# Tighter ordering of the routing chain, slot computation, token scatter and result write-back in a mixture-of-experts FFN kernel

A Trainium2 kernel in raw Bass, reviewed for correctness before it was run.

## The reference

~~~python
import numpy as np
import jax
import jax.numpy as jnp
def _softmax(x, axis=-1):
    return jax.nn.softmax(x, axis=axis)
def _gelu(x):
    return jax.nn.gelu(x, approximate=True)
def _silu(x):
    return jax.nn.silu(x)
def _sigmoid(x):
    return jax.nn.sigmoid(x)
def _layernorm(x, axis=-1, eps=1e-05):
    m = jnp.mean(x, axis=axis, keepdims=True)
    v = jnp.var(x, axis=axis, keepdims=True)
    return (x - m) / jnp.sqrt(v + eps)
def _scatter_add(tgt, idx, src, axis=0):
    return tgt.at[idx].add(src)
def _segment_sum(src, seg, n):
    return jax.ops.segment_sum(src, seg, n)
kernel_name = 'mk_adaln_ffn_d1_seqx_r8_3508ba'
def setup_inputs(seed: int=0):
    np.random.seed(seed)
    _w = jnp.asarray
    def _rec_inputs():
        import jax
        import jax.numpy as jnp
        _rk = jax.random.key(seed)
        x = -7.109e-05 + 0.9999 * jax.random.normal(jax.random.fold_in(_rk, 1), (32, 32, 256), jnp.float32)
        _lenS = 32 - jax.random.randint(jax.random.fold_in(_rk, 7), (32,), 0, max(1, 32 // 4) + 1, jnp.int32)
        _lenS2 = 32 - jax.random.randint(jax.random.fold_in(_rk, 8), (32,), 0, max(1, 32 // 4) + 1, jnp.int32)
        itok_B_1_198 = jax.random.randint(jax.random.fold_in(_rk, 11), (32,), 1, 199, jnp.int32)
        return (x, itok_B_1_198)
    x, itok_B_1_198 = _rec_inputs()
    def _L0_cond_setup():
        import jax, jax.numpy as jnp
        import numpy as np
        B, C, T = (128, 32, 256)
        S, D = (200, 32)
        key = jax.random.key(seed)
        k1, k2, k3 = jax.random.split(key, 3)
        x = jax.random.normal(k1, (B, C, T), dtype=jnp.float32)
        conditions = jax.random.randint(k2, (B,), 0, S, dtype=jnp.int64)
        weights = jax.random.normal(k3, (S, C, D), dtype=jnp.float32) / jnp.sqrt(jnp.float32(C))
        return {'x': x, 'conditions': conditions, 'weights': weights}
    _L0_cond_all = _L0_cond_setup()
    _L0_cond_in = {k: v for k, v in _L0_cond_all.items() if k in ('weights',)}
    del _L0_cond_all
    def _L0_ffn_setup():
        import jax, jax.numpy as jnp
        import numpy as np
        TOP_K = 4
        key = jax.random.key(seed)
        ks = jax.random.split(key, 8)
        B, S, D, E, H, HS = (2, 256, 256, 16, 128, 512)
        scaled = lambda k, shape, fan: jax.random.normal(k, shape, jnp.float32) * fan ** (-0.5)
        return {'x': jax.random.normal(ks[0], (B, S, D), jnp.float32), 'w_router': scaled(ks[1], (D, E), D), 'we1': scaled(ks[2], (E, D, H), D), 'we3': scaled(ks[3], (E, D, H), D), 'we2': scaled(ks[4], (E, H, D), H), 'ws1': scaled(ks[5], (D, HS), D), 'ws3': scaled(ks[6], (D, HS), D), 'ws2': scaled(ks[7], (HS, D), HS)}
    _L0_ffn_all = _L0_ffn_setup()
    _L0_ffn_in = {k: v for k, v in _L0_ffn_all.items() if k in ('w_router', 'we1', 'we3', 'we2', 'ws1', 'ws3', 'ws2')}
    del _L0_ffn_all
    return {'x': x, 'itok_B_1_198': itok_B_1_198, 'L0_cond_weights': _L0_cond_in['weights'], 'L0_ffn_w_router': _L0_ffn_in['w_router'], 'L0_ffn_we1': _L0_ffn_in['we1'], 'L0_ffn_we3': _L0_ffn_in['we3'], 'L0_ffn_we2': _L0_ffn_in['we2'], 'L0_ffn_ws1': _L0_ffn_in['ws1'], 'L0_ffn_ws3': _L0_ffn_in['ws3'], 'L0_ffn_ws2': _L0_ffn_in['ws2']}
def reference(x, itok_B_1_198, L0_cond_weights, L0_ffn_w_router, L0_ffn_we1, L0_ffn_we3, L0_ffn_we2, L0_ffn_ws1, L0_ffn_ws3, L0_ffn_ws2):
    import jax
    import jax.numpy as jnp
    def _L0_cond_ref(x, conditions, weights):
        import jax, jax.numpy as jnp
        import numpy as np
        B, C, T = (128, 32, 256)
        S, D = (200, 32)
        w = weights[conditions]
        return jnp.einsum('bct,bcd->bdt', x, w)
    def _L0_ffn_ref(x, w_router, we1, we3, we2, ws1, ws3, ws2):
        import jax, jax.numpy as jnp
        import numpy as np
        TOP_K = 4
        B, S, D = x.shape
        T = B * S
        E = w_router.shape[1]
        xt = x.reshape(T, D)
        probs = jax.nn.softmax(xt @ w_router, axis=-1)
        top_w, top_i = jax.lax.top_k(probs, TOP_K)
        top_w = top_w / jnp.sum(top_w, axis=-1, keepdims=True)
        cw = jnp.zeros((T, E), xt.dtype).at[jnp.arange(T)[:, None], top_i].add(top_w)
        g = jax.nn.silu(jnp.einsum('td,edh->teh', xt, we1)) * jnp.einsum('td,edh->teh', xt, we3)
        g = g * cw[:, :, None]
        moe_out = jnp.einsum('teh,ehd->td', g, we2)
        shared = jax.nn.silu(xt @ ws1) * (xt @ ws3) @ ws2
        k = TOP_K
        out = shared / (k + 1) + moe_out * (k / (k + 1))
        return out.reshape(B, S, D)
    x = x + _L0_ffn_ref(_L0_cond_ref(x, itok_B_1_198, L0_cond_weights), L0_ffn_w_router, L0_ffn_we1, L0_ffn_we3, L0_ffn_we2, L0_ffn_ws1, L0_ffn_ws3, L0_ffn_ws2)
    return x
_drawn_inputs = setup_inputs
def setup_inputs(seed=0):
    import zlib
    import numpy as np
    out = dict(_drawn_inputs(seed))
    spreads = {}
    factors = {}
    for name, (base, spread) in spreads.items():
        noise = np.random.default_rng([zlib.crc32(name.encode()), seed]).standard_normal(out[name].shape)
        drawn = base * np.exp(spread * noise) if base else spread * noise
        out[name] = jnp.asarray(drawn.astype(out[name].dtype))
    for name, factor in factors.items():
        out[name] = (out[name] * factor).astype(out[name].dtype)
    return out
~~~

## The kernel before

This version passed the check below.

Parts that the change does not touch are left out, as marked.

~~~python
from contextlib import ExitStack
import numpy as np
import concourse.bass as bass
from concourse import mybir
ALU = mybir.AluOpType
ACT = mybir.ActivationFunctionType
AX = mybir.AxisListType
F32 = mybir.dt.float32
BF16 = mybir.dt.bfloat16
F32R = mybir.dt.float32r
I32 = mybir.dt.int32
U32 = mybir.dt.uint32
P = 128
TOP_K = 4
def adaln_ffn(nc, x, itok, cond_w, w_router, we1, we3, we2, ws1, ws3, ws2, out):
    B, C, D = x.shape
    E, _, H = we1.shape
    HS = ws1.shape[1]
    T = B * C
    KD = D // P
    TT = T // P
    Q = P // C
    HALF = T // 2
    TH = HALF // P
    NSH = HS // H
    UNITS = NSH + E
    WC = 2 * KD * H + D
    RAW = 4
    LEAD = 2
    STAY_WARM = 7
    ROUNDED = [1, 1, 1, 2, 2, 2, 2, 3]
    AMID = [0, 1, 1, 1, 1, 1, 1, 1]
    BEHIND = [0, 0, 0, 1, 1, 1, 1, 0]
    LAST = 3
    POOL_E = 2
    WARM = 8
    TILES = T * TOP_K // P
    ITEMS = TILES + E - 1
    PAIRS = (ITEMS + 1) // 2
    ITEMS_UP = 2 * PAIRS
    XW = D + 2
    RESULTS = T * TOP_K
    KEY = 2 * RESULTS
    RING = 4
    LAG = 2
    assert POOL_E + sum(ROUNDED) == E and POOL_E + sum(AMID) + sum(BEHIND) + LAST == E
    assert NSH == RAW and E % RAW == 0 and H == P and D == 2 * H and HALF == 512 and TH == 4
    with ExitStack() as ctx:
        def sb(name, shape, dt=F32):
            return ctx.enter_context(nc.sbuf_tensor(name, shape, dt))
        def sem(name):
            return ctx.enter_context(nc.semaphore(name))
        sent = nc.dram_tensor("sent", [RESULTS, XW], F32).ap()
        result = nc.dram_tensor("result", [RESULTS, D], F32).ap()
# ... lines 55 to 64 left out
        y_row = rows[:, :].rearrange("p (c t w) -> p c t w", c=2, w=XW)
        where_i = sb("where_i", [P, TT, TOP_K], I32)
        where = sb("where", [P, TT, TOP_K])
        key = sb("key", [P, TT, TOP_K])
        wr = sb("wr", [P, KD, E])
        wr_pair = sb("wr_pair", [P, KD, 2, E], F32R)
# ... lines 71 to 74 left out
        w_lo = sb("w_lo", [P, E, WC], F32R)
        back_in = w_lo[:, :, :].rearrange("p e n -> p (e n)")[:, 0:TT * TOP_K * D].bitcast(F32).rearrange("p (t k d) -> p t k d", t=TT, k=TOP_K)
        sil = sb("sil", [P, 2, HALF])
        g = sb("g", [P, 2, HALF])
        g_hi = sb("g_hi", [P, 2, HALF], F32R)
        g_lo = sb("g_lo", [P, 2, HALF], F32R)
        xt = sb("xt", [P, RING, 2, XW])
        yo = sb("yo", [P, RING, 2, D])
        warm = yo[:, 0, :, :].rearrange("p i d -> p (i d)")
        dest_i = sb("dest_i", [P, PAIRS, 2], I32)
        lg = sb("lg", [P, TT, E])
# ... lines 86 to 88 left out
        prec = sb("prec", [P, TT])
        top_v = sb("top_v", [P, TT, 8])
        top_i = sb("top_i", [P, TT, 8], U32)
        top_f = sb("top_f", [P, TT, TOP_K])
        top_w = sb("top_w", [P, TT, TOP_K])
        top_s = sb("top_s", [P, TT])
        top_r = sb("top_r", [P, TT])
        iota_i = sb("iota_i", [P, E], I32)
        iota_e = sb("iota_e", [P, E])
        pick = sb("pick", [P, TT, TOP_K, E])
        picked = sb("picked", [P, TT, TOP_K, E])
        mask = sb("mask", [P, TT, E], BF16)
        tri = sb("tri", [P, P], BF16)
        ones = sb("ones", [P, P], BF16)
        tri_e = sb("tri_e", [P, E, E])
        count = sb("count", [P, E])
        before_e = sb("before_e", [P, E, E])
        base_e = sb("base_e", [P, E])
        end_e = sb("end_e", [P, E])
        span_i = sb("span_i", [P, 2, E], I32)
# ... lines 109 to 113 left out
        stride = sb("stride", [P, E])
        slot_te = sb("slot_te", [P, TT, E])
        slot_i = sb("slot_i", [P, TT, TOP_K], I32)
        item_i = sb("item_i", [P, ITEMS_UP], I32)
        item = sb("item", [P, ITEMS_UP])
# ... lines 119 to 121 left out
        item_t = sb("item_t", [P, ITEMS_UP])
        row_w = sb("row_w", [P, RING, 2])
        item_e_i = sb("item_e_i", [1, PAIRS + 1, 4], I32)
        item_t_i = sb("item_t_i", [1, ITEMS_UP], I32)
        gate_ps = [ctx.enter_context(nc.psum_tensor(f"gate_ps{h}", [P, HALF], F32)) for h in range(2)]
        up_ps = [ctx.enter_context(nc.psum_tensor(f"up_ps{h}", [P, HALF], F32)) for h in range(2)]
        down_ps = [[ctx.enter_context(nc.psum_tensor(f"down_ps{h}{j}", [P, HALF], F32)) for j in range(2)]
# ... lines 129 to 133 left out
        row_ps = [down_ps[0][0], down_ps[0][1], gate_ps[1], up_ps[1]]
        xt_ps, gu_ps, out_ps = ([b[:, :].rearrange("p (i d) -> p i d", i=2) for b in banks] for banks in (gate_ps, up_ps, down_ps[1]))
        gt_ps = [b[:, 0:2 * P].rearrange("p (i d) -> p i d", i=2) for b in down_ps[0]]
        tx = [y[:, :, 0:HALF].rearrange("p b (i d) -> p b i d", i=2) for y in (y_hi, y_lo)]
# ... lines 138 to 159 left out
        key_done = sem("key_done")
        route = sem("route")
        exp_in = sem("exp_in")
        exp_done = sem("exp_done")
        mask_done = sem("mask_done")
        rank_done = sem("rank_done")
        slot_done = sem("slot_done")
        items_done = sem("items_done")
        token_sent = [sem(f"token_sent{k}") for k in range(TOP_K)]
        w_in = [sem(f"w_in{k}") for k in range(RAW)]
        lead_hi = sem("lead_hi")
# ... lines 171 to 195 left out
        t_down = sem("t_down")
        t_out = sem("t_out")
        result_out = [sem(f"result_out{r}") for r in range(RING)]
        back = [sem(f"back{t}") for t in range(TT)]
# ... lines 200 to 211 left out
        def of(w, e, a, b):
            return w[:, bass.ds(e, 1), a:b].rearrange("p a n -> p (a n)")
        def spread(v, n):
            return v.rearrange("p (a b) -> p a b", b=1).to_broadcast((v.shape[0], v.shape[1], n))
        def repeat(v, n):
            return v.rearrange("p (b a) -> p b a", b=1).to_broadcast((v.shape[0], n, v.shape[1]))
        START = LAG + RING
        LOOPS = (PAIRS - START) // RING
        def rounds(eng, body):
            def at(q, r):
                def pair(d):
                    a, b = (q, r - d) if r >= d else (q - 1, r - d + RING)
                    if isinstance(q, int) and not 0 <= RING * a + b < PAIRS:
                        return None
                    return a, b
                body(pair)
            for i in range(START):
                at(i // RING, i % RING)
            with eng.Fori(0, LOOPS) as m:
                for u in range(RING):
                    at(m + (START + u) // RING, (START + u) % RING)
# ... lines 233 to 236 left out
        def halves(n):
            return 1 if ITEMS % 2 and isinstance(n, int) and n == PAIRS - 1 else 2
        def reused(pair):
            return not isinstance(pair[0], int) or pair[0] > 0
        block = ctx.enter_context(nc.Block())
        @block.sync
        def _(sp):
            sp.dma_start(itok_all[:, :], itok.rearrange("(a b) -> a b", a=1).to_broadcast((P, B))).then_inc(itok_in, 16)
            for h in range(2):
                sp.dma_start(acc[:, TH * h:TH * h + TH, :], x_tiles[:, TH * h:TH * h + TH, :]).then_inc(x_in[h], 16)
            def load(k, s1, s3, s2):
                for m, s in enumerate((s1, s3)):
                    dst = w_raw[:, k, 0:2 * KD * H].rearrange("p (k m h) -> p k m h", k=KD, m=2)[:, :, m, :]
                    sp.dma_start(dst, s).then_inc(w_in[k], 16)
                sp.dma_start(w2(w_raw, k), s2).then_inc(w_in[k], 16)
            def load_expert(k, e):
                s1, s3 = (w.rearrange("e (k p) h -> e p k h", p=P)[bass.ds(e, 1)]
                          .rearrange("e p k h -> (e p) k h") for w in (we1, we3))
                load(k, s1, s3, we2[bass.ds(e, 1)].rearrange("e h d -> (e h) d"))
            for k in range(NSH):
                s1, s3 = (w.rearrange("(k p) (s h) -> s p k h", p=P, h=H)[k] for w in (ws1, ws3))
                load(k, s1, s3, ws2[k * H:(k + 1) * H, :])
            for k in range(RAW):
                if k < LEAD:
                    sp.wait_ge(lead_split, k + 1)
                else:
                    sp.wait_ge(pool_split, k - LEAD + 1)
                load_expert(k, k)
            for k in range(POOL_E):
                sp.wait_ge(pool_split, NSH - LEAD + k + 1)
                load_expert(k, RAW + k)
            for k in range(POOL_E, RAW):
                sp.wait_ge(late_split, k - POOL_E + 1)
                load_expert(k, RAW + k)
            with sp.Fori(2, E // RAW) as i:
                for k in range(RAW):
                    sp.wait_ge(late_split, (i - 1) * RAW + k - POOL_E + 1)
                    load_expert(k, i * RAW + k)
            for k in range(TOP_K):
                sp.wait_ge(token_sent[k], 16 * TT)
            sp.wait_ge(items_done, 5)
            loads = []
            def load_tiles(n):
                registers = [sp.alloc_register(f"tile{len(loads)}_{i}") for i in range(2)]
                loads.append(n)
                sp.load(registers, item_t_i[0:1, bass.ds(2 * n, 2)])
                return [sp.snap(r, donate=True, min_val=0, max_val=TILES - 1) for r in registers]
            def load_pair(pair):
                t = pair(0)
                if t is None:
                    return
                tiles = load_tiles(number(t))
                if reused(t):
                    sp.wait_ge(t_dest, number(t) - RING + 1)
                for i in range(2):
                    src = sent.rearrange("(t p) w -> t p w", p=P)[bass.ds(tiles[i], 1)].rearrange("t p w -> (t p) w")
                    sp.dma_start(xt[:, t[1], i, :], src).then_inc(xt_in[t[1]], 16)
            rounds(sp, load_pair)
            for r in range(RING):
                sp.wait_ge(result_out[r], 16 * sum(halves(n) for n in range(r, PAIRS, RING)))
            for t in range(TT):
                src = result.rearrange("(t p k) d -> t p (k d)", p=P, k=TOP_K)[t]
                sp.dma_start(back_in[:, t, :, :].rearrange("p k d -> p (k d)"), src).then_inc(back[t], 16)
        @block.gpsimd
        def _(pool):
            pool.iota(chan_i[:, :], pattern=[[-C, Q]], base=0, channel_multiplier=1).then_inc(iota_done, 1)
            pool.iota(iota_i[:, :], pattern=[[1, E]], base=0, channel_multiplier=0).then_inc(const_done, 1)
            pool.iota(item_i[:, :], pattern=[[1, ITEMS_UP]], base=0, channel_multiplier=0).then_inc(const_done, 1)
            pool.iota(where_i[:, :, :], pattern=[[TOP_K * P, TT], [1, TOP_K]], base=0, channel_multiplier=TOP_K).then_inc(const_done, 1)
            pool.memset(ident[:, :], 1.0).then_inc(const_done, 1)
            pool.memset(tri[:, :], 1.0).then_inc(const_done, 1)
            pool.memset(tri_e[:, :, :], 1.0).then_inc(const_done, 1)
            pool.memset(ones[:, :], 1.0).then_inc(const_done, 1)
            pool.wait_ge(const_done, 7)
            pool.affine_select(out=ident[:, :], in_=ident[:, :], compare_op=ALU.is_equal, fill=0.0, base=0,
                               pattern=[[-1, P]], channel_multiplier=1).then_inc(const_done, 1)
            pool.affine_select(out=tri[:, :], in_=tri[:, :], compare_op=ALU.is_gt, fill=0.0, base=0,
# ... lines 314 to 317 left out
            for t in range(TT):
                pool.indirect_dma_start(
                    cond_g[:, t, :], None, cond_rows,
                    bass.IndirectOffsetOnAxis(ap=gather_idx[:, t:t + 1], axis=0),
                ).then_inc(gathered[t // TH], 16)
            pool.wait_ge(zeroed, 2)
            zeros = xt[:, :, :, :].rearrange("p r i w -> p (r i w)")[:, 0:WC]
            for n in range(NSH - LEAD + POOL_E):
                k, use, slot = (n + LEAD, 1, w_slot(n + LEAD)) if n < NSH - LEAD else (n + LEAD - NSH, 2, n + LEAD - NSH)
                pool.wait_ge(w_in[k], 48 * use)
                pool.tensor_tensor(w_hi[:, slot, :], w_raw[:, k, :], zeros, ALU.add).then_inc(pool_hi, 1)
                pool.wait_ge(pool_hi, n + 1)
                pool.tensor_tensor(w_lo[:, slot, :], w_raw[:, k, :], w_hi[:, slot, :].bitcast(F32), ALU.subtract).then_inc(pool_split, 1)
            pool.wait_ge(key_done, 2)
            pool.wait_ge(row_out, 8)
            pool.wait_ge(slot_done, 1)
            for k in range(TOP_K):
                if k >= 2:
                    pool.wait_ge(token_sent[k - 2], 16 * TT)
                    pool.tensor_copy(y_row[:, k % 2, :, D].bitcast(I32), key[:, :, k]).then_inc(key_done, 1)
                    pool.tensor_copy(y_row[:, k % 2, :, D + 1], top_w[:, :, k]).then_inc(key_done, 1)
                    pool.wait_ge(key_done, 2 * k)
                for t in range(TT):
                    pool.indirect_dma_start(
                        sent, bass.IndirectOffsetOnAxis(ap=slot_i[:, t, k:k + 1], axis=0),
                        y_row[:, k % 2, t, :], None,
                    ).then_inc(token_sent[k], 16)
            for n in range(PAIRS):
                r = n % RING
                pool.wait_ge(t_dest, n + 1)
                pool.wait_ge(t_out, n + 1)
                for i in range(halves(n)):
                    pool.indirect_dma_start(
                        result, bass.IndirectOffsetOnAxis(ap=dest_i[:, n, i:i + 1], axis=0),
                        yo[:, r, i, :], None, bounds_check=RESULTS - 1, oob_is_err=False,
                    ).then_inc(result_out[r], 16)
        @block.scalar
        def _(act):
            act.dma_start(wr[:, :, :], w_router.rearrange("(k p) e -> p k e", p=P)).then_inc(wr_in, 16)
            act.wait_ge(wr_in, 16)
            act.activation(wr_pair[:, :, 0, :], wr[:, :, :], ACT.Copy).then_inc(wr_hi_done, 1)
            def lead(k):
                act.wait_ge(w_in[k], 48)
                act.activation(w_hi[:, w_slot(k), :], w_raw[:, k, :], ACT.Copy).then_inc(lead_hi, 1)
            lead(0)
            lead(1)
            for h in range(2):
                for k in range(KD):
                    act.wait_ge(cond_done, KD * h + k + 1)
                    act.activation(y_hi[:, k, h * HALF:(h + 1) * HALF], y_ps[h][k][:, :], ACT.Copy).then_inc(y_hi_done, 1)
            for h in range(2):
                act.wait_ge(lgt_done, h + 1)
                act.activation(lgt[:, h * HALF:(h + 1) * HALF], lgt_ps[h], ACT.Copy).then_inc(lgt_out, 1)
            def copy_rows(j):
                act.wait_ge(row_done, j + 1)
                for c in range(2):
                    act.activation(y_row[:, c, 2 * j:2 * j + 2, 0:D], row_ps[j][:, :].rearrange("p (i d) -> p i d", i=2), ACT.Copy).then_inc(row_out, 1)
            copy_rows(0)
            act.wait_ge(exp_in, 1)
# ... lines 377 to 379 left out
            def late(e):
                act.wait_ge(w_in[e % RAW], 48 * (e // RAW + 2))
                if e >= w_slot(0):
                    act.wait_ge(down_done, 2 * (e - w_slot(0) + 1))
                act.activation(w_hi[:, e, :], w_raw[:, e % RAW, :], ACT.Copy).then_inc(late_hi, 1)
            for s in range(2 * NSH):
                h = s % 2
# ... lines 387 to 391 left out
                if s >= 2:
                    act.wait_ge(down_done, s - 1)
                act.activation(g_hi[:, h, :], g[:, h, :], ACT.Copy).then_inc(g_hi_done, 1)
                first = POOL_E + sum(ROUNDED[:s])
                for e in range(first, first + ROUNDED[s]):
                    late(e)
            def pair_round(pair):
                if t := pair(2):
                    n, b, m = number(t), t[1] % 2, halves(number(t))
                    act.wait_ge(t_g_turned, n + 1)
                    act.activation(tg[0][:, b, 0:m, :], gt_ps[b][:, 0:m, :], ACT.Copy).then_inc(t_g_hi, 1)
                if t := pair(0):
                    n, b, m = number(t), t[1] % 2, halves(number(t))
                    act.wait_ge(t_turned, n + 1)
                    act.activation(tx[0][:, b, 0:m, :], xt_ps[b][:, 0:m, :], ACT.Copy).then_inc(t_x_hi, 1)
                if t := pair(1):
                    n, b, m = number(t), t[1] % 2, halves(number(t))
                    act.wait_ge(t_gate_up, n + 1)
                    act.activation(t_sil[:, b, 0:m, :], gu_ps[b][:, 0:m, 0:H], ACT.Silu).then_inc(t_silu, 1)
                if t := pair(2):
                    n, m = number(t), halves(number(t))
                    if reused(t):
                        act.wait_ge(result_out[t[1]], 32 * t[0])
                    act.wait_ge(t_down, n + 1)
                    act.wait_ge(t_weight, n + 1)
                    for i in range(m):
                        ins = act.activation(yo[:, t[1], i, :], out_ps[t[1] % 2][:, i, :], ACT.Copy, scale=row_w[:, t[1], i:i + 1])
                    ins.then_inc(t_out, 1)
            act.wait_ge(late_split, E - POOL_E)
            rounds(act, pair_round)
            for t in range(TT):
                act.wait_ge(combined, 3 * t + 3)
                act.dma_start(out_tiles[:, t, :], acc[:, t, :]).then_inc(out_done, 16)
            act.wait_ge(out_done, 16 * TT)
        @block.vector
        def _(dve):
            dve.memset(warm, 0.0).then_inc(warm_ready, 1)
            dve.wait_ge(iota_done, 1)
            dve.tensor_copy(chan[:, :], chan_i[:, :]).then_inc(route, 1)
            dve.wait_ge(route, 1)
            dve.wait_ge(itok_in, 16)
            for q in range(Q):
                r = slice(q * C, (q + 1) * C)
                dve.tensor_scalar(gather_idx[r, :], itok_all[r, q::Q], float(C), chan[r, q:q + 1], ALU.mult, ALU.add).then_inc(idx_done, 1)
            dve.memset(cond_bd[:, :, :], 0.0).then_inc(zeroed, 1)
            dve.memset(xt[:, :, :, :], 0.0).then_inc(zeroed, 1)
            dve.memset(item_e_i[:, :, :], 0).then_inc(zeroed, 1)
            dve.wait_ge(wr_hi_done, 1)
            dve.tensor_tensor(wr_pair[:, :, 1, :], wr[:, :, :], wr_pair[:, :, 0, :].bitcast(F32), ALU.subtract).then_inc(wr_lo_done, 1)
            dve.wait_ge(zeroed, 3)
            def block_diagonal(h):
                dve.wait_ge(gathered[h], 16 * TH)
                for q in range(Q):
                    r = slice(q * C, (q + 1) * C)
                    t = slice(TH * h, TH * h + TH)
                    dve.tensor_copy(cond_bd[r, t, r], cond_g[r, t, :]).then_inc(bd_done, 1)
            def rest_of_lead(k):
# ... lines 449 to 454 left out
            for h in range(2):
                for k in range(KD):
                    dve.wait_ge(y_hi_done, KD * h + k + 1)
                    r = slice(h * HALF, (h + 1) * HALF)
                    dve.tensor_tensor(y_lo[:, k, r], y_ps[h][k][:, :], y_hi[:, k, r].bitcast(F32), ALU.subtract).then_inc(y_lo_done, 1)
            def gated(s):
# ... lines 461 to 463 left out
                if s >= 2:
                    dve.wait_ge(g_hi_done, s - 1)
                    dve.wait_ge(g_lo_done, s - 1)
                dve.tensor_tensor(g[:, h, :], sil[:, h, :], up_ps[h][:, :], ALU.mult).then_inc(g_done, 1)
            done = [1]
            def step(ins):
                done[0] += 1
                ins.then_inc(route, 1)
            def chain(ins):
                step(ins)
                dve.wait_ge(route, done[0])
            dve.wait_ge(const_done, 10)
            step(dve.tensor_copy(iota_e[:, :], iota_i[:, :]))
            step(dve.tensor_copy(where[:, :, :], where_i[:, :, :]))
            step(dve.tensor_copy(item[:, :], item_i[:, :]))
            dve.wait_ge(lg_done, 1)
            lg_v = lg_ps[:, 0:TT * 2 * E].rearrange("p (t m e) -> p t m e", e=E, m=2)
            chain(dve.tensor_reduce(lg[:, :, :], lg_v.rearrange("p t m e -> p t e m"), AX.X, ALU.add))
            chain(dve.tensor_reduce(lmax[:, :], lg[:, :, :], AX.X, ALU.max))
            dve.tensor_tensor(lg[:, :, :], lg[:, :, :], spread(lmax[:, :], E), ALU.subtract).then_inc(exp_in, 1)
            dve.wait_ge(exp_done, 1)
            chain(dve.tensor_reduce(psumv[:, :], prob[:, :, :], AX.X, ALU.add))
            chain(dve.reciprocal(prec[:, :], psumv[:, :]))
            chain(dve.tensor_tensor(prob[:, :, :], prob[:, :, :], spread(prec[:, :], E), ALU.mult))
            for t in range(TT):
                step(dve.max(top_v[:, t, :], prob[:, t, :]))
            dve.wait_ge(route, done[0])
            for t in range(TT):
                step(dve.max_index(top_i[:, t, :], top_v[:, t, :], prob[:, t, :]))
            dve.wait_ge(route, done[0])
            chain(dve.tensor_copy(top_f[:, :, :], top_i[:, :, 0:TOP_K]))
            chain(dve.tensor_tensor(pick[:, :, :, :].rearrange("p t k e -> p (t k) e"), repeat(iota_e[:, :], TT * TOP_K),
                                    spread(top_f[:, :, :].rearrange("p t k -> p (t k)"), E), ALU.is_equal))
            with nc.allow_low_precision(reason="0 and 1 are exact in bfloat16"):
                dve.tensor_reduce(mask[:, :, :], pick[:, :, :, :].rearrange("p t k e -> p t e k"), AX.X, ALU.add).then_inc(mask_done, 1)
            chain(dve.scalar_tensor_tensor(out=key[:, :, :], in0=top_f[:, :, :], scalar=float(KEY), in1=where[:, :, :], op0=ALU.mult, op1=ALU.add))
            dve.tensor_copy(y_row[:, :, :, D].bitcast(I32), key[:, :, 0:2].rearrange("p t k -> p k t")).then_inc(key_done, 1)
            chain(dve.tensor_reduce(top_s[:, :], top_v[:, :, 0:TOP_K], AX.X, ALU.add))
            chain(dve.reciprocal(top_r[:, :], top_s[:, :]))
            chain(dve.tensor_scalar(top_r[:, :], top_r[:, :], TOP_K / (TOP_K + 1.0), None, ALU.mult))
            chain(dve.tensor_tensor(top_w[:, :, :], top_v[:, :, 0:TOP_K], spread(top_r[:, :], TOP_K), ALU.mult))
            dve.tensor_copy(y_row[:, :, :, D + 1], top_w[:, :, 0:2].rearrange("p t k -> p k t")).then_inc(key_done, 1)
            dve.wait_ge(rank_done, 1)
            rank_v = rank_ps[:, 0:(TT + 1) * E].rearrange("p (t e) -> p t e", e=E)
            def before(out, v):
                chain(dve.tensor_tensor(before_e[:, :, :], tri_e[:, :, :], repeat(v, E), ALU.mult))
                chain(dve.tensor_reduce(out, before_e[:, :, :], AX.X, ALU.add))
            chain(dve.tensor_copy(count[:, :], rank_v[:, TT, :]))
            before(base_e[:, :], count[:, :])
            chain(dve.tensor_tensor(slot_te[:, :, :], repeat(base_e[:, :], TT), rank_v[:, 0:TT, :], ALU.add))
            chain(dve.tensor_tensor(picked[:, :, :, :], pick[:, :, :, :],
                                    slot_te[:, :, :].rearrange("p t (a e) -> p t a e", a=1).to_broadcast((P, TT, TOP_K, E)), ALU.mult))
            with nc.allow_low_precision(reason="whole numbers"):
                dve.tensor_reduce(slot_i[:, :, :], picked[:, :, :, :], AX.X, ALU.add).then_inc(slot_done, 1)
            def spans():
                chain(dve.tensor_tensor(end_e[:, :], base_e[:, :], count[:, :], ALU.add))
                step(dve.tensor_copy(span_i[:, 0, :], base_e[:, :]))
                chain(dve.tensor_scalar(span_i[:, 1, :], end_e[:, :], float(P - 1), None, ALU.add))
                chain(dve.tensor_scalar(span_i[:, :, :], span_i[:, :, :], P.bit_length() - 1, None, ALU.logical_shift_right))
                chain(dve.tensor_copy(span[:, :, :], span_i[:, :, :]))
                chain(dve.tensor_tensor(spanned[:, :], span[:, 1, :], span[:, 0, :], ALU.subtract))
                chain(dve.scalar_tensor_tensor(out=count[:, :], in0=count[:, :], scalar=1.0, in1=spanned[:, :], op0=ALU.min, op1=ALU.mult))
                before(base_i[:, :], count[:, :])
                step(dve.tensor_tensor(end_i[:, :], base_i[:, :], count[:, :], ALU.add))
                step(dve.memset(stride[:, :], 0.0))
                chain(dve.tensor_tensor(ahead[:, :], span[:, 0, :], base_i[:, :], ALU.subtract))
                chain(dve.tensor_tensor(stride[:, 0:E - 1], ahead[:, 1:E], ahead[:, 0:E - 1], ALU.subtract))
            def experts_of_items():
                chain(dve.tensor_tensor(ended[:, :, :], repeat(end_i[:, :], ITEMS_UP), spread(item[:, :], E), ALU.is_le))
                chain(dve.tensor_reduce(item_e[:, :], ended[:, :, :], AX.X, ALU.add))
                pair_e = item_e[0:1, :].rearrange("p (n i) -> p n i", i=2)
                dve.tensor_scalar(item_e_i[:, 0:PAIRS, 0:2], pair_e, float(E - 1), None, ALU.min).then_inc(items_done, 1)
                dve.tensor_scalar(item_e_i[:, 1:PAIRS + 1, 2:4], pair_e, float(E - 1), None, ALU.min).then_inc(items_done, 1)
                dve.tensor_scalar(item_key[:, :, :], item_e[:, :].rearrange("p (n i) -> p n i", i=2), float(KEY), None, ALU.mult).then_inc(items_done, 1)
            def tiles_of_items():
                chain(dve.tensor_tensor(ended[:, :, :], ended[:, :, :], repeat(stride[:, :], ITEMS_UP), ALU.mult))
                chain(dve.tensor_reduce(item_t[:, :], ended[:, :, :], AX.X, ALU.add))
                dve.tensor_tensor(item_t[:, :], item_t[:, :], item[:, :], ALU.add).then_inc(items_done, 1)
                dve.wait_ge(items_done, 4)
                dve.tensor_scalar(item_t_i[:, :], item_t[0:1, :], float(TILES - 1), None, ALU.min).then_inc(items_done, 1)
            gated(0)
            def late(e):
# ... lines 546 to 567 left out
            for h in range(2):
                dve.wait_ge(down_done, 2 * NSH - 1 + h)
                for j in range(2):
                    t = TH * h + 2 * j
                    dve.scalar_tensor_tensor(out=acc[:, t:t + 2, :], in0=down_ps[h][j][:, :].rearrange("p (i d) -> p i d", i=2),
                                             scalar=1.0 / (TOP_K + 1), in1=acc[:, t:t + 2, :], op0=ALU.mult, op1=ALU.add).then_inc(added, 1)
                late(E - 2 + h)
            def pair_round(pair):
# ... lines 576 to 579 left out
                if t := pair(0):
                    n, r, b, m = number(t), t[1], t[1] % 2, halves(number(t))
                    dve.wait_ge(t_x_hi, n + 1)
                    dve.tensor_tensor(tx[1][:, b, 0:m, :], xt_ps[b][:, 0:m, :], tx[0][:, b, 0:m, :].bitcast(F32), ALU.subtract).then_inc(t_x_lo, 1)
                    dve.tensor_copy(row_w[:, r, 0:m], xt[:, r, 0:m, D + 1]).then_inc(t_weight, 1)
                    dest = dest_i[:, bass.ds(n, 1), 0:m].rearrange("p a i -> p (a i)")
                    keys = xt[:, r, 0:m, D].bitcast(I32)
                    dve.tensor_tensor(dest, keys, item_key[:, bass.ds(n, 1), 0:m].rearrange("p a i -> p (a i)"), ALU.bitwise_xor).then_inc(t_dest, 1)
                if t := pair(1):
                    n, b, m = number(t), t[1] % 2, halves(number(t))
                    dve.wait_ge(t_silu, n + 1)
                    dve.tensor_tensor(t_gated[:, b, 0:m, :], t_sil[:, b, 0:m, :], gu_ps[b][:, 0:m, H:2 * H], ALU.mult).then_inc(t_g, 1)
            rounds(dve, pair_round)
            for t in range(TT):
                half = yo[:, t % RING, :, :]
                dve.wait_ge(back[t], 16)
                dve.tensor_tensor(half, back_in[:, t, 0:2, :], back_in[:, t, 2:4, :], ALU.add).then_inc(combined, 1)
                dve.wait_ge(combined, 3 * t + 1)
                dve.tensor_tensor(half[:, 0, :], half[:, 0, :], half[:, 1, :], ALU.add).then_inc(combined, 1)
                dve.wait_ge(combined, 3 * t + 2)
                dve.tensor_tensor(acc[:, t, :], acc[:, t, :], half[:, 0, :], ALU.add).then_inc(combined, 1)
        @block.tensor
        def _(pe):
# ... lines 603 to 605 left out
            for h in range(2):
                pe.wait_ge(x_in[h], 16)
                pe.wait_ge(bd_done, Q * (h + 1))
                for k in range(KD):
                    for t in range(TH * h, TH * h + TH):
                        c = (t % TH) * P
                        last = pe.matmul(y_ps[h][k][:, c:c + P], acc[:, t, k * P:(k + 1) * P], cond_bd[:, t, :],
                                         start=True, stop=True)
# ... lines 614 to 630 left out
            pe.wait_ge(const_done, 10)
            pe.wait_ge(lgt_out, 2)
            for t in range(TT):
                last = pe.transpose(lg_ps[:, t * 2 * E:(t + 1) * 2 * E], lgt[:, t * P:(t + 1) * P], ident[0:2 * E, 0:2 * E])
            last.then_inc(lg_done, 1)
            for j in range(1, 4):
                token_rows(j)
            def ranks():
                pe.wait_ge(mask_done, 1)
                m = mask[:, :, :].rearrange("p t e -> p (t e)")
                pe.matmul(rank_ps[:, 0:TT * E], tri[:, :], m, start=True, stop=False, skip_group_check=True)
                for t in range(TT):
                    n = TT - t
                    last = pe.matmul(rank_ps[:, (t + 1) * E:(TT + 1) * E].rearrange("p (n e) -> p n e", e=E), ones[:, :],
                                     repeat(mask[:, t, :], n), start=False, stop=(t == TT - 1), skip_group_check=True)
                last.then_inc(rank_done, 1)
            def down(s):
                h, k = s % 2, w_slot(s // 2)
                pe.wait_ge(g_hi_done, s + 1)
                pe.wait_ge(g_lo_done, s + 1)
                if s < 2:
                    pe.wait_ge(row_out, 4)
                if s == 1:
                    pe.wait_ge(slot_done, 1)
                for j in range(2):
                    for i in range(2):
                        c = (2 * j + i) * P
                        for m, (a, b) in enumerate([(g_hi, w_hi), (g_hi, w_lo), (g_lo, w_hi)]):
                            last = pe.matmul(down_ps[h][j][:, i * D:(i + 1) * D], a[:, h, c:c + P], w2(b, k), start=(s < 2 and m == 0 and i == 0),
                                             stop=(s >= 2 * NSH - 2 and m == 2), skip_group_check=True)
                last.then_inc(down_done, 1)
            for s in range(2 * NSH):
                h, u = s % 2, s // 2
                if h == 0:
                    if u < LEAD:
                        pe.wait_ge(lead_split, u + 1)
                    else:
                        pe.wait_ge(pool_split, u - LEAD + 1)
                if s == 1:
                    ranks()
                    pe.wait_ge(row_out, 8)
                for m, (ps, free, ready) in enumerate([(gate_ps, silu_done, gate_done), (up_ps, g_done, up_done)]):
                    if s >= 2:
                        pe.wait_ge(free, s - 1)
                    n = 0
                    for kd in range(KD):
                        for a, b in [(w_hi, y_hi), (w_hi, y_lo), (w_lo, y_hi)]:
# ... lines 678 to 690 left out
            def pair_round(pair):
# ... lines 692 to 698 left out
                if pair(1) or pair(2):
                    experts = load_experts(number(pair(1)) if pair(1) else number(pair(2)) + 1)
                if t := pair(2):
                    n, b = number(t), t[1] % 2
# ... lines 703 to 717 left out
                if t := pair(2):
                    n, b = number(t), t[1] % 2
                    pe.wait_ge(t_g_lo, n + 1)
                    for i in range(halves(number(t))):
                        for m, (a, w) in enumerate([(0, w_hi), (1, w_hi), (0, w_lo)]):
                            last = pe.matmul(out_ps[b][:, i, :], tg[a][:, b, i, :], of(w, experts[2 + i], 2 * KD * H, WC), start=(m == 0), stop=(m == 2))
                    last.then_inc(t_down, 1)
            pe.wait_ge(added, 2)
# ... lines 726 to 733 left out
_INS = ["x", "itok_B_1_198", "L0_cond_weights", "L0_ffn_w_router", "L0_ffn_we1", "L0_ffn_we3", "L0_ffn_we2",
        "L0_ffn_ws1", "L0_ffn_ws3", "L0_ffn_ws2"]
def kernel(**inputs):
# ... lines 737 to 740 left out
    for name in _INS:
        a = np.ascontiguousarray(inputs[name])
        arrays[f"in_{name}"] = a
        args.append(nc.dram_tensor(f"in_{name}", a.shape, mybir.dt.from_np(a.dtype), kind="ExternalInput").ap())
    out = nc.dram_tensor("out", inputs["x"].shape, F32, kind="ExternalOutput").ap()
# ... lines 746 to 748 left out
~~~

## The change

The change shortens the serial stretch between the router and the expert stage. On the vector engine, independent routing steps (top-k sum, reciprocal, index copy, one-hot, weights, key) are interleaved so that each waits only for its own producer. Slot numbers are produced in two halves of the token tiles, so the scatter can start on the first half. Result rows are written back per item instead of per pair, and the sync engine loads its first tile registers before it waits for the scatter to finish.

~~~diff
--- before.py
+++ after.py
@@ -271,10 +271,8 @@
             with sp.Fori(2, E // RAW) as i:
                 for k in range(RAW):
                     sp.wait_ge(late_split, (i - 1) * RAW + k - POOL_E + 1)
                     load_expert(k, i * RAW + k)
-            for k in range(TOP_K):
-                sp.wait_ge(token_sent[k], 16 * TT)
             sp.wait_ge(items_done, 5)
             loads = []
             def load_tiles(n):
                 registers = [sp.alloc_register(f"tile{len(loads)}_{i}") for i in range(2)]
@@ -285,8 +283,11 @@
                 t = pair(0)
                 if t is None:
                     return
                 tiles = load_tiles(number(t))
+                if isinstance(t[0], int) and t == (0, 0):
+                    for k in range(TOP_K):
+                        sp.wait_ge(token_sent[k], 16 * TT)
                 if reused(t):
                     sp.wait_ge(t_dest, number(t) - RING + 1)
                 for i in range(2):
                     src = sent.rearrange("(t p) w -> t p w", p=P)[bass.ds(tiles[i], 1)].rearrange("t p w -> (t p) w")
@@ -337,17 +338,19 @@
                     pool.tensor_copy(y_row[:, k % 2, :, D].bitcast(I32), key[:, :, k]).then_inc(key_done, 1)
                     pool.tensor_copy(y_row[:, k % 2, :, D + 1], top_w[:, :, k]).then_inc(key_done, 1)
                     pool.wait_ge(key_done, 2 * k)
                 for t in range(TT):
+                    if k == 0 and t == TH:
+                        pool.wait_ge(slot_done, 2)
                     pool.indirect_dma_start(
                         sent, bass.IndirectOffsetOnAxis(ap=slot_i[:, t, k:k + 1], axis=0),
                         y_row[:, k % 2, t, :], None,
                     ).then_inc(token_sent[k], 16)
             for n in range(PAIRS):
                 r = n % RING
                 pool.wait_ge(t_dest, n + 1)
-                pool.wait_ge(t_out, n + 1)
                 for i in range(halves(n)):
+                    pool.wait_ge(t_out, 2 * n + i + 1)
                     pool.indirect_dma_start(
                         result, bass.IndirectOffsetOnAxis(ap=dest_i[:, n, i:i + 1], axis=0),
                         yo[:, r, i, :], None, bounds_check=RESULTS - 1, oob_is_err=False,
                     ).then_inc(result_out[r], 16)
@@ -414,10 +417,9 @@
                         act.wait_ge(result_out[t[1]], 32 * t[0])
                     act.wait_ge(t_down, n + 1)
                     act.wait_ge(t_weight, n + 1)
                     for i in range(m):
-                        ins = act.activation(yo[:, t[1], i, :], out_ps[t[1] % 2][:, i, :], ACT.Copy, scale=row_w[:, t[1], i:i + 1])
-                    ins.then_inc(t_out, 1)
+                        act.activation(yo[:, t[1], i, :], out_ps[t[1] % 2][:, i, :], ACT.Copy, scale=row_w[:, t[1], i:i + 1]).then_inc(t_out, 1)
             act.wait_ge(late_split, E - POOL_E)
             rounds(act, pair_round)
             for t in range(TT):
                 act.wait_ge(combined, 3 * t + 3)
@@ -489,33 +491,45 @@
                 step(dve.max(top_v[:, t, :], prob[:, t, :]))
             dve.wait_ge(route, done[0])
             for t in range(TT):
                 step(dve.max_index(top_i[:, t, :], top_v[:, t, :], prob[:, t, :]))
-            dve.wait_ge(route, done[0])
-            chain(dve.tensor_copy(top_f[:, :, :], top_i[:, :, 0:TOP_K]))
-            chain(dve.tensor_tensor(pick[:, :, :, :].rearrange("p t k e -> p (t k) e"), repeat(iota_e[:, :], TT * TOP_K),
-                                    spread(top_f[:, :, :].rearrange("p t k -> p (t k)"), E), ALU.is_equal))
+            found = done[0]
+            step(dve.tensor_reduce(top_s[:, :], top_v[:, :, 0:TOP_K], AX.X, ALU.add))
+            dve.wait_ge(route, found)
+            step(dve.tensor_copy(top_f[:, :, :], top_i[:, :, 0:TOP_K]))
+            dve.wait_ge(route, found + 1)
+            step(dve.reciprocal(top_r[:, :], top_s[:, :]))
+            dve.wait_ge(route, found + 2)
+            step(dve.tensor_tensor(pick[:, :, :, :].rearrange("p t k e -> p (t k) e"), repeat(iota_e[:, :], TT * TOP_K),
+                                   spread(top_f[:, :, :].rearrange("p t k -> p (t k)"), E), ALU.is_equal))
+            dve.wait_ge(route, found + 3)
+            step(dve.scalar_tensor_tensor(out=top_w[:, :, :], in0=top_v[:, :, 0:TOP_K], scalar=TOP_K / (TOP_K + 1.0),
+                                          in1=spread(top_r[:, :], TOP_K), op0=ALU.mult, op1=ALU.mult))
+            step(dve.scalar_tensor_tensor(out=key[:, :, :], in0=top_f[:, :, :], scalar=float(KEY), in1=where[:, :, :], op0=ALU.mult, op1=ALU.add))
+            dve.wait_ge(route, found + 4)
             with nc.allow_low_precision(reason="0 and 1 are exact in bfloat16"):
                 dve.tensor_reduce(mask[:, :, :], pick[:, :, :, :].rearrange("p t k e -> p t e k"), AX.X, ALU.add).then_inc(mask_done, 1)
-            chain(dve.scalar_tensor_tensor(out=key[:, :, :], in0=top_f[:, :, :], scalar=float(KEY), in1=where[:, :, :], op0=ALU.mult, op1=ALU.add))
+            dve.wait_ge(route, found + 6)
             dve.tensor_copy(y_row[:, :, :, D].bitcast(I32), key[:, :, 0:2].rearrange("p t k -> p k t")).then_inc(key_done, 1)
-            chain(dve.tensor_reduce(top_s[:, :], top_v[:, :, 0:TOP_K], AX.X, ALU.add))
-            chain(dve.reciprocal(top_r[:, :], top_s[:, :]))
-            chain(dve.tensor_scalar(top_r[:, :], top_r[:, :], TOP_K / (TOP_K + 1.0), None, ALU.mult))
-            chain(dve.tensor_tensor(top_w[:, :, :], top_v[:, :, 0:TOP_K], spread(top_r[:, :], TOP_K), ALU.mult))
             dve.tensor_copy(y_row[:, :, :, D + 1], top_w[:, :, 0:2].rearrange("p t k -> p k t")).then_inc(key_done, 1)
             dve.wait_ge(rank_done, 1)
             rank_v = rank_ps[:, 0:(TT + 1) * E].rearrange("p (t e) -> p t e", e=E)
             def before(out, v):
                 chain(dve.tensor_tensor(before_e[:, :, :], tri_e[:, :, :], repeat(v, E), ALU.mult))
                 chain(dve.tensor_reduce(out, before_e[:, :, :], AX.X, ALU.add))
-            chain(dve.tensor_copy(count[:, :], rank_v[:, TT, :]))
-            before(base_e[:, :], count[:, :])
+            before(base_e[:, :], rank_v[:, TT, :])
             chain(dve.tensor_tensor(slot_te[:, :, :], repeat(base_e[:, :], TT), rank_v[:, 0:TT, :], ALU.add))
-            chain(dve.tensor_tensor(picked[:, :, :, :], pick[:, :, :, :],
-                                    slot_te[:, :, :].rearrange("p t (a e) -> p t a e", a=1).to_broadcast((P, TT, TOP_K, E)), ALU.mult))
-            with nc.allow_low_precision(reason="whole numbers"):
-                dve.tensor_reduce(slot_i[:, :, :], picked[:, :, :, :], AX.X, ALU.add).then_inc(slot_done, 1)
+            for h in range(2):
+                r = slice(TH * h, TH * h + TH)
+                step(dve.tensor_tensor(picked[:, r, :, :], pick[:, r, :, :],
+                                       slot_te[:, r, :].rearrange("p t (a e) -> p t a e", a=1).to_broadcast((P, TH, TOP_K, E)), ALU.mult))
+                if h == 0:
+                    step(dve.tensor_copy(count[:, :], rank_v[:, TT, :]))
+                    dve.wait_ge(route, done[0] - 1)
+                else:
+                    dve.wait_ge(route, done[0])
+                with nc.allow_low_precision(reason="whole numbers"):
+                    dve.tensor_reduce(slot_i[:, r, :], picked[:, r, :, :], AX.X, ALU.add).then_inc(slot_done, 1)
             def spans():
                 chain(dve.tensor_tensor(end_e[:, :], base_e[:, :], count[:, :], ALU.add))
                 step(dve.tensor_copy(span_i[:, 0, :], base_e[:, :]))
                 chain(dve.tensor_scalar(span_i[:, 1, :], end_e[:, :], float(P - 1), None, ALU.add))
@@ -650,9 +664,9 @@
                 pe.wait_ge(g_lo_done, s + 1)
                 if s < 2:
                     pe.wait_ge(row_out, 4)
                 if s == 1:
-                    pe.wait_ge(slot_done, 1)
+                    pe.wait_ge(slot_done, 2)
                 for j in range(2):
                     for i in range(2):
                         c = (2 * j + i) * P
                         for m, (a, b) in enumerate([(g_hi, w_hi), (g_hi, w_lo), (g_lo, w_hi)]):
~~~

## The check

The check is the build for the chip, then a run in the instruction-level simulator with its race detector on. The run must end, and the outputs must be finite and agree with the reference within bounds. The ways it can end:

A. it passes
B. a data race: two accesses to the same memory (SBUF, PSUM or DRAM) that nothing orders, a PSUM bank conflict among them
C. a semaphore race: a wait that different increments can meet, or an increment or clear that is not ordered with a wait and can change what the wait sees
D. deadlock or hang: instructions wait on each other for ever, whether the build finds the cycle, the simulator stops, or the run times out
E. NaN or inf turns up in an output or on the way
F. wrong values: finite, but they differ from the reference by more than the check allows
G. a read of memory that was never written or still holds another tile's data, or an access out of bounds
H. the build refuses the kernel: no space, an operand or instruction that the hardware rules do not allow, or a check of the builder such as low-precision accumulation
I. the chip stops the program with an error

## The review, before the run

**`route` counts on the vector engine.** These carry the most risk, because several waits now ask for less than the number of increments already issued. After `found`, the steps are top_s (+1), top_f (+2), top_r (+3), pick (+4), top_w (+5) and key (+6).
- top_f reads top_i after `wait_ge(route, found)`.
- top_r reads top_s after +1.
- pick reads top_f after +2.
- top_w reads top_r after +3. key also reads top_f, already covered by +2.
- The mask reduction reads pick after +4.
- Both `y_row` copies follow +6.
- top_s reads top_v, which the full wait after the `dve.max` loop covers.

Only the vector engine increments `route`, and it runs in order. A partial count therefore names one fixed prefix of increments.

**Slot halves.** Take d as the count after the slot_te chain.
- For h=0, picked is d+1 and the count copy is d+2. `wait_ge(route, done[0] - 1)` is d+1, which is the picked half that the reduction reads.
- For h=1, picked is d+3 and the wait is d+3, which also covers count before `spans()` reads it.
- The write of picked's second half overlaps the reduction of the first, at disjoint bytes.

**`slot_done`.** It now reaches 2.
- Pool waits 1, issues t=0..3 at k=0, then waits 2 at `t == TH`. Later k run after that.
- Offsets for t<4 lie in the first half of `slot_i`, while the vector engine may still be writing the second. `dest_i` already worked this way, with Pool reading one pair while another is written.
- Nothing on the vector engine's path to the second increment waits on this scatter, so no cycle forms.

**rank_ps.** `before(base_e, rank_v[:, TT, :])` and the count copy now both read PSUM, the count copy later than the old single copy did. All of these reads precede the second `slot_done`. The tensor engine's `down(1)` wait was raised to 2, so it cannot overwrite early. Each instruction takes only one PSUM input.

**`t_out`.** ITEMS = 32+15 = 47, PAIRS = 24, and the last pair has one half.
- Scalar increments once per item: 23·2+1 = 47.
- Pool waits `2 * n + i + 1`, which ends at 46+0+1 = 47.
- Every pair before the last has two halves, including those in the dynamic loop, so the formula holds throughout.
- An old per-pair wait elsewhere would now pass early. The visible `out_ps` matmul block has none and waits on `t_g_lo`. Bank reuse is ordered because scalar's `t_g_hi` for the later pair follows its `yo` writes in program order.

**`yo` reuse.** Scalar still waits `result_out[...] >= 32 * t[0]` before either activation. Pool cannot issue the new pair's first half until its own `t_out`, so no early DMA increments mix into that count. A DMA reading item 0 overlaps scalar writing item 1, at disjoint bytes.

**Sync engine.** The register load needs only `item_t_i`, covered by `items_done` 5. The token waits run at `(0, 0)` before the first `dma_start`, and program order covers later rounds. Loop-valued pairs fail the `isinstance` test. The `xt` zeros that Pool borrowed are still not overwritten early.

**`key_done`.** The vector engine gives 2, then Pool adds 2 for each of k=2 and k=3, waiting for 4 and 6. The producers of key and top_w finish before those copies.

**Shapes and numerics.** `slot_te[:, r, :]` broadcasts to (128, 4, 4, 16), matching the picked slice. The fused top_w computes (v·0.8)·r instead of v·(0.8·r), a rounding-level difference. Whole-number slots are unchanged. The integer reduction stays inside `allow_low_precision`.

**Least trust:** the same-engine partial `route` waits, together with any omitted line that might still count `t_out` or `slot_done` in the old units. The visible blocks leave no need for such a wait.

A 90%, B 4%, C 2%, D 1%, E 0.5%, F 1%, G 0.5%, H 1%, I 0%.

Forecast: A.

## The result

The version passed the check.

## An earlier try

An earlier version of this change failed with a data race:

~~~text
RaceCondition: Single-core race (core 0)
READ(top_v) without proper synchronization with prior op WRITE(top_v) which is DVE instruction #34, but this READ is only synchronized with DVE instructions through #33.
Prior Instruction I-1081 : DVE Max wait:S[route]>=9 out=[dt.float32@top_v_set:[[64, 128], [1, 8]]] in=[dt.float32@prob_set:[[128, 128], [1, 16]]]  update:S[route]++1
Current Instruction I-1089 : DVE TensorReduce out=[dt.float32@top_s_set:[[8, 128], [1, 8]]] in=[dt.float32@top_v_set:[[64, 128], [8, 8], [1, 4]]] op=AluOpType.add axis=AxisListType.X  update:S[route]++1
~~~

From that version to this one:

~~~diff
--- before.py
+++ after.py
@@ -266,32 +266,33 @@
                 sp.wait_ge(pool_split, NSH - LEAD + k + 1)
                 load_expert(k, RAW + k)
             for k in range(POOL_E, RAW):
                 sp.wait_ge(late_split, k - POOL_E + 1)
                 load_expert(k, RAW + k)
             with sp.Fori(2, E // RAW) as i:
                 for k in range(RAW):
                     sp.wait_ge(late_split, (i - 1) * RAW + k - POOL_E + 1)
                     load_expert(k, i * RAW + k)
-            for k in range(TOP_K):
-                sp.wait_ge(token_sent[k], 16 * TT)
             sp.wait_ge(items_done, 5)
             loads = []
             def load_tiles(n):
                 registers = [sp.alloc_register(f"tile{len(loads)}_{i}") for i in range(2)]
                 loads.append(n)
                 sp.load(registers, item_t_i[0:1, bass.ds(2 * n, 2)])
                 return [sp.snap(r, donate=True, min_val=0, max_val=TILES - 1) for r in registers]
             def load_pair(pair):
                 t = pair(0)
                 if t is None:
                     return
                 tiles = load_tiles(number(t))
+                if isinstance(t[0], int) and t == (0, 0):
+                    for k in range(TOP_K):
+                        sp.wait_ge(token_sent[k], 16 * TT)
                 if reused(t):
                     sp.wait_ge(t_dest, number(t) - RING + 1)
                 for i in range(2):
                     src = sent.rearrange("(t p) w -> t p w", p=P)[bass.ds(tiles[i], 1)].rearrange("t p w -> (t p) w")
                     sp.dma_start(xt[:, t[1], i, :], src).then_inc(xt_in[t[1]], 16)
             rounds(sp, load_pair)
             for r in range(RING):
                 sp.wait_ge(result_out[r], 16 * sum(halves(n) for n in range(r, PAIRS, RING)))
             for t in range(TT):
@@ -482,39 +483,38 @@
             chain(dve.tensor_reduce(lg[:, :, :], lg_v.rearrange("p t m e -> p t e m"), AX.X, ALU.add))
             chain(dve.tensor_reduce(lmax[:, :], lg[:, :, :], AX.X, ALU.max))
             dve.tensor_tensor(lg[:, :, :], lg[:, :, :], spread(lmax[:, :], E), ALU.subtract).then_inc(exp_in, 1)
             dve.wait_ge(exp_done, 1)
             chain(dve.tensor_reduce(psumv[:, :], prob[:, :, :], AX.X, ALU.add))
             chain(dve.reciprocal(prec[:, :], psumv[:, :]))
             chain(dve.tensor_tensor(prob[:, :, :], prob[:, :, :], spread(prec[:, :], E), ALU.mult))
             for t in range(TT):
                 step(dve.max(top_v[:, t, :], prob[:, t, :]))
-            largest = done[0]
-            step(dve.tensor_reduce(top_s[:, :], top_v[:, :, 0:TOP_K], AX.X, ALU.add))
-            dve.wait_ge(route, largest)
+            dve.wait_ge(route, done[0])
             for t in range(TT):
                 step(dve.max_index(top_i[:, t, :], top_v[:, t, :], prob[:, t, :]))
             found = done[0]
-            dve.wait_ge(route, largest + 1)
-            step(dve.reciprocal(top_r[:, :], top_s[:, :]))
+            step(dve.tensor_reduce(top_s[:, :], top_v[:, :, 0:TOP_K], AX.X, ALU.add))
             dve.wait_ge(route, found)
             step(dve.tensor_copy(top_f[:, :, :], top_i[:, :, 0:TOP_K]))
             dve.wait_ge(route, found + 1)
-            step(dve.scalar_tensor_tensor(out=top_w[:, :, :], in0=top_v[:, :, 0:TOP_K], scalar=TOP_K / (TOP_K + 1.0),
-                                          in1=spread(top_r[:, :], TOP_K), op0=ALU.mult, op1=ALU.mult))
+            step(dve.reciprocal(top_r[:, :], top_s[:, :]))
             dve.wait_ge(route, found + 2)
             step(dve.tensor_tensor(pick[:, :, :, :].rearrange("p t k e -> p (t k) e"), repeat(iota_e[:, :], TT * TOP_K),
                                    spread(top_f[:, :, :].rearrange("p t k -> p (t k)"), E), ALU.is_equal))
+            dve.wait_ge(route, found + 3)
+            step(dve.scalar_tensor_tensor(out=top_w[:, :, :], in0=top_v[:, :, 0:TOP_K], scalar=TOP_K / (TOP_K + 1.0),
+                                          in1=spread(top_r[:, :], TOP_K), op0=ALU.mult, op1=ALU.mult))
             step(dve.scalar_tensor_tensor(out=key[:, :, :], in0=top_f[:, :, :], scalar=float(KEY), in1=where[:, :, :], op0=ALU.mult, op1=ALU.add))
             dve.wait_ge(route, found + 4)
             with nc.allow_low_precision(reason="0 and 1 are exact in bfloat16"):
                 dve.tensor_reduce(mask[:, :, :], pick[:, :, :, :].rearrange("p t k e -> p t e k"), AX.X, ALU.add).then_inc(mask_done, 1)
-            dve.wait_ge(route, found + 5)
+            dve.wait_ge(route, found + 6)
             dve.tensor_copy(y_row[:, :, :, D].bitcast(I32), key[:, :, 0:2].rearrange("p t k -> p k t")).then_inc(key_done, 1)
             dve.tensor_copy(y_row[:, :, :, D + 1], top_w[:, :, 0:2].rearrange("p t k -> p k t")).then_inc(key_done, 1)
             dve.wait_ge(rank_done, 1)
             rank_v = rank_ps[:, 0:(TT + 1) * E].rearrange("p (t e) -> p t e", e=E)
             def before(out, v):
                 chain(dve.tensor_tensor(before_e[:, :, :], tri_e[:, :, :], repeat(v, E), ALU.mult))
                 chain(dve.tensor_reduce(out, before_e[:, :, :], AX.X, ALU.add))
             before(base_e[:, :], rank_v[:, TT, :])
             chain(dve.tensor_tensor(slot_te[:, :, :], repeat(base_e[:, :], TT), rank_v[:, 0:TT, :], ALU.add))
~~~

## Which parts matter

Each of these was run through the same check:

- the change without its part at lines 341 to 350 (from `pool.indirect_dma_start(`) of the kernel before: failed with a data race ("RaceCondition: Single-core race (core 0) / READ(slot_i) without proper synchronization with prior op WRITE(slot_i) which is DVE instruction #66, but this READ is only synchronized with DVE instructions through #64. / Prior Instruction I-1102 : DVE TensorReduce wait:S[route]>=37 out=[dt.int32@slot_i_set+16:[[32, 128], [1, 16]]] in=[dt.float32@picked_set+256:[[512, 128], [16, 16], [1, 16]]] op=AluOpType.add axis=AxisListType.X  update:S[slot_done]++1")
- the change without its part at lines 493 to 504 (from `dve.wait_ge(route, done[0])`) of the kernel before: passed the check
- the change without its part at lines 511 to 654 (from `chain(dve.tensor_copy(count[:, :], rank_v[:, TT, :]))`) of the kernel before: deadlocked ("DeadlockException: Deadlock detected! / simulate(): machine quiescent with 39 timeline(s) still parked — deadlock: /   core 0 I-1255: parked on SemWait { wait: SyncWait { sync_type: semaphore, id: 157, ant_name: Some("t_x_hi"), wait_mode: sem_ge_imm, wait_value: Some(1), wait_reg: None }, receive_overhead_ns: 7 }")

## Why

**The vector chain.** `done` starts at 1, and by count the `prob` multiply is `route` 9. The eight `dve.max` steps are 10 to 17, the eight `max_index` steps 18 to 25, so `found` is 25. Then come top_s 26, top_f 27, top_r 28, pick 29, top_w 30 and key 31.

Each wait names the producer of what follows. `found + 1` (26) covers top_s before `reciprocal`, and `found + 2` (27) covers top_f before pick and key. `found + 3` (28) covers top_r before top_w, and `found + 4` (29) covers pick before the mask. `found + 6` (31) covers key and top_w before the two `y_row` copies.

top_v is covered by the full wait kept after the max loop, and the earlier try decides this point. There `step(dve.tensor_reduce(top_s[:, :], ...))` stood before that wait. The detector reported a READ(top_v) against the first Max, `wait:S[route]>=9`, writing at offset 0. Issuing on one engine in order was not accepted as ordering. The Trainium skill's VectorE page says the same of silicon: the drain does not make a same-engine read-after-write safe.

The change without the reordering at lines 493 to 504 also passed. That reordering is therefore not needed to pass the check and, as finally placed, does not fail it.

**Two halves of `slot_i`.** Counting on, `before` gives 32 and 33, slot_te 34, first picked 35, count copy 36, second picked 37. The first reduction waits for 35 through `done[0] - 1`, the second for 37. The second number is confirmed by the tool text of a part-left-out run: a TensorReduce with `wait:S[route]>=37`, out `slot_i_set+16`, in `picked_set+256`.

Pool uses tiles 0 to 3 after `slot_done` 1 and the rest after `pool.wait_ge(slot_done, 2)` at `t == TH`, with TH = 4. With the Pool part left out, the detector reported READ(slot_i) against that second reduction, DVE #66, with synchronisation only through #64.

With the part at lines 511 to 654 left out, the run deadlocked. There the vector engine has one `slot_done` increment. Pool issues four scatters at k=0 and then waits for 2, which nothing can supply.

The sync engine's later wait for `token_sent[0]` wants 16·8 = 128, and only four DMAs can give 64. So no `xt` load is issued, and the expert stage starves. The printed parked wait, `t_x_hi` at 1, is downstream of this; the link through the tensor engine lies in left-out lines. The two parts only work together.

**`t_out` per item.** ITEMS = 47 and PAIRS = 24, with one half in the last pair. Scalar increments 47 times, and Pool's last wait is 2·23 + 0 + 1 = 47. Keeping `t_out >= n + 1` would let pair 0 write its second half after only the first was ready. The left-out Pool part included this line, but that run stopped on slot_i first, so the `t_out` slip is not run by itself. Keeping one increment per pair gives 24, which cannot meet 47; that is also not run.

`yo` is protected by `act.wait_ge(result_out[t[1]], 32 * t[0])`. Pool issues a new pair's first half only after that item's own `t_out`, so its completions cannot help meet scalar's wait.

**Sync engine.** Moving the token waits under `t == (0, 0)` is safe because they still precede the first read of `sent`. The register load before them needs only `item_t_i`, covered by `items_done` 5.

**Not settled.** Whether the tensor engine's `slot_done` wait had to be 2 was not run on its own. The count copy (36) is issued before the first `slot_done` reduction, and that reduction does not wait for it. The detector's "through #64" wording suggests it credits earlier instructions of that engine. Which bank `rank_ps` shares is in left-out lines.

## On a chip

The skill's VectorE page reports stale same-engine reads on trn2 without a semaphore, and the waits here put one between each reordered producer and its reader. Nothing shown reports a chip run, so whether Pool's finer interleaving with the scalar and vector engines holds on silicon, or saves time, rests on nothing shown.

## The review in hindsight

The forecast was right. The deciding step for the chain was "top_s reads top_v, which the full wait after the `dve.max` loop covers": an earlier try without that wait ahead of top_s raced at exactly this read. The count of `slot_done` to 2, matched with Pool's wait at `t == TH`, was the other deciding step. Leaving out Pool's side gave a race on `slot_i`, and leaving out the vector side gave a deadlock.

The review's wait of d+3 for the second picked half agrees with the printed `wait:S[route]>=37`. Naming the partial `route` waits as the place of least trust also fits the earlier failure. No step of the review is contradicted by the runs. Its `t_out` count of 47 agrees with the code, though no run tested that part alone.

## What to carry to other kernels

When independent steps on one engine are interleaved and full waits become partial ones, number every increment, check that no other engine or DMA raises that semaphore, and check that each reader's wait reaches its producer's number. A reader moved ahead of an existing wait loses that ordering even on the same engine. When one signal is split into two, change producer and consumer together: the consumer's part left out gave a race here, and the producer's part left out gave a deadlock.
